# New order of the degree-ranked tiles, with the row buffers, scratch rows and overlaid regions of the large SBUF tensor resized to match

A Trainium2 kernel in raw Bass, reviewed for correctness before it was run.

## The reference

~~~python
import numpy as np
import jax
import jax.numpy as jnp
def _softmax(x, axis=-1):
    return jax.nn.softmax(x, axis=axis)
def _gelu(x):
    return jax.nn.gelu(x, approximate=True)
def _silu(x):
    return jax.nn.silu(x)
def _sigmoid(x):
    return jax.nn.sigmoid(x)
def _layernorm(x, axis=-1, eps=1e-05):
    m = jnp.mean(x, axis=axis, keepdims=True)
    v = jnp.var(x, axis=axis, keepdims=True)
    return (x - m) / jnp.sqrt(v + eps)
def _scatter_add(tgt, idx, src, axis=0):
    return tgt.at[idx].add(src)
def _segment_sum(src, seg, n):
    return jax.ops.segment_sum(src, seg, n)
kernel_name = 'mk_adj_preln_d4_adj_r2_58a23c'
def setup_inputs(seed: int=0):
    np.random.seed(seed)
    _w = jnp.asarray
    def _rec_inputs():
        import jax
        import jax.numpy as jnp
        _gk = jax.random.key(seed)
        x = -0.000929 + 1 * jax.random.normal(jax.random.fold_in(_gk, 1), (8, 2048, 64), jnp.float32)
        _a = jax.random.bernoulli(jax.random.fold_in(_gk, 2), 0.000976562, (2048, 2048))
        _a = jnp.logical_or(_a, jnp.swapaxes(_a, -1, -2))
        _a = jnp.logical_or(_a, jnp.eye(2048, dtype=bool))
        adj = _a.astype(jnp.int32)
        return (x, adj)
    x, adj = _rec_inputs()
    def _L0_gnn_setup():
        import jax, jax.numpy as jnp
        import numpy as np
        ALPHA = 0.2
        BN_EPS = 1e-05
        NEG_INF = -9000000000000000.0
        key = jax.random.key(seed)
        k1, k2, k3, k4 = jax.random.split(key, 4)
        B, N, Fin, Fout = (4, 2048, 64, 64)
        h = jax.random.normal(k1, (B, N, Fin), dtype=jnp.float32)
        adj = jax.random.randint(k2, (N, N), 0, 2, dtype=jnp.int32)
        gain = 1.414
        bW = gain * np.sqrt(6.0 / (Fin + Fout))
        W = jax.random.uniform(k3, (Fin, Fout), dtype=jnp.float32, minval=-bW, maxval=bW)
        ba = gain * np.sqrt(6.0 / (2 * Fout + 1))
        a = jax.random.uniform(k4, (2 * Fout, 1), dtype=jnp.float32, minval=-ba, maxval=ba)
        gamma = jnp.ones((N,), dtype=jnp.float32)
        beta = jnp.zeros((N,), dtype=jnp.float32)
        return {'h': h, 'adj': adj, 'W': W, 'a': a, 'gamma': gamma, 'beta': beta}
    _L0_gnn_all = _L0_gnn_setup()
    _L0_gnn_in = {k: v for k, v in _L0_gnn_all.items() if k in ('W', 'a', 'gamma', 'beta')}
    del _L0_gnn_all
    def _L1_gnn_setup():
        import jax, jax.numpy as jnp
        import numpy as np
        NEG = -1e+16
        LN_EPS = 1e-05
        def _gat_layer(h, mask, b):
            scores = jnp.einsum('...nd,...md->...nm', h, h)
            scores = jnp.where(mask, scores, NEG)
            attn = jax.nn.softmax(scores, axis=-1)
            return jnp.einsum('...nm,...md->...nd', attn, h) + b
        key = jax.random.key(seed)
        ks = jax.random.split(key, 6)
        B, N, C, H, D = (8, 1024, 64, 4, 64)
        x = jax.random.normal(ks[0], (B, N, C), dtype=jnp.float32)
        graph = jax.random.randint(ks[1], (N, N), 0, 2, dtype=jnp.int32)
        bnd_h = float(np.sqrt(6.0 / (C + D)))
        Wh = jax.random.uniform(ks[2], (H, D, C), jnp.float32, -bnd_h, bnd_h)
        bh = jnp.zeros((H, D), jnp.float32)
        bnd_o = float(np.sqrt(6.0 / (H * D + D)))
        Wo = jax.random.uniform(ks[3], (D, H * D), jnp.float32, -bnd_o, bnd_o)
        bo = jnp.zeros((D,), jnp.float32)
        gamma = jnp.ones((D,), jnp.float32)
        beta = jnp.zeros((D,), jnp.float32)
        return {'x': x, 'graph': graph, 'Wh': Wh, 'bh': bh, 'Wo': Wo, 'bo': bo, 'gamma': gamma, 'beta': beta}
    _L1_gnn_all = _L1_gnn_setup()
    _L1_gnn_in = {k: v for k, v in _L1_gnn_all.items() if k in ('Wh', 'bh', 'Wo', 'bo', 'gamma', 'beta')}
    del _L1_gnn_all
    def _L2_gnn_setup():
        import jax, jax.numpy as jnp
        import numpy as np
        B, N, C_IN, C_OUT = (8, 2048, 64, 64)
        NEG_INF = -9000000000000000.0
        LEAKY_SLOPE = 0.01
        key = jax.random.key(seed)
        kx, ka, kw, kq, kk = jax.random.split(key, 5)
        X = jax.random.normal(kx, (B, N, C_IN), dtype=jnp.float32)
        A = jax.random.randint(ka, (N, N), 0, 2, dtype=jnp.int32)
        def xavier(k, shape):
            fan_in, fan_out = shape
            bound = 1.414 * np.sqrt(6.0 / (fan_in + fan_out))
            return jax.random.uniform(k, shape, jnp.float32, -bound, bound)
        weight = xavier(kw, (C_IN, C_OUT))
        query = xavier(kq, (C_IN, C_OUT))
        key_p = xavier(kk, (C_IN, C_OUT))
        return {'X': X, 'A': A, 'weight': weight, 'query': query, 'key_p': key_p}
    _L2_gnn_all = _L2_gnn_setup()
    _L2_gnn_in = {k: v for k, v in _L2_gnn_all.items() if k in ('weight', 'query', 'key_p')}
    del _L2_gnn_all
    def _L3_gnn_setup():
        import jax, jax.numpy as jnp
        import numpy as np
        ALPHA = 0.2
        MASK_VAL = -9000000000000000.0
        B, N, FIN, FOUT = (8, 1024, 64, 64)
        key = jax.random.key(seed)
        k1, k2, k3, k4 = jax.random.split(key, 4)
        x = jax.random.normal(k1, (B, N, FIN), dtype=jnp.float32)
        adj = jax.random.randint(k2, (N, N), 0, 2, dtype=jnp.int32)
        W = jax.random.normal(k3, (FOUT, FIN), dtype=jnp.float32) * 0.1
        a = jax.random.normal(k4, (2 * FOUT, 1), dtype=jnp.float32) * 0.1
        return {'x': x, 'adj': adj, 'W': W, 'a': a}
    _L3_gnn_all = _L3_gnn_setup()
    _L3_gnn_in = {k: v for k, v in _L3_gnn_all.items() if k in ('W', 'a')}
    del _L3_gnn_all
    return {'x': x, 'adj': adj, 'L0_gnn_W': _L0_gnn_in['W'], 'L0_gnn_a': _L0_gnn_in['a'], 'L0_gnn_gamma': _L0_gnn_in['gamma'], 'L0_gnn_beta': _L0_gnn_in['beta'], 'L1_gnn_Wh': _L1_gnn_in['Wh'], 'L1_gnn_bh': _L1_gnn_in['bh'], 'L1_gnn_Wo': _L1_gnn_in['Wo'], 'L1_gnn_bo': _L1_gnn_in['bo'], 'L1_gnn_gamma': _L1_gnn_in['gamma'], 'L1_gnn_beta': _L1_gnn_in['beta'], 'L2_gnn_weight': _L2_gnn_in['weight'], 'L2_gnn_query': _L2_gnn_in['query'], 'L2_gnn_key_p': _L2_gnn_in['key_p'], 'L3_gnn_W': _L3_gnn_in['W'], 'L3_gnn_a': _L3_gnn_in['a']}
def reference(x, adj, L0_gnn_W, L0_gnn_a, L0_gnn_gamma, L0_gnn_beta, L1_gnn_Wh, L1_gnn_bh, L1_gnn_Wo, L1_gnn_bo, L1_gnn_gamma, L1_gnn_beta, L2_gnn_weight, L2_gnn_query, L2_gnn_key_p, L3_gnn_W, L3_gnn_a):
    import jax
    import jax.numpy as jnp
    def _L0_gnn_ref(h, adj, W, a, gamma, beta):
        import jax, jax.numpy as jnp
        import numpy as np
        ALPHA = 0.2
        BN_EPS = 1e-05
        NEG_INF = -9000000000000000.0
        N = adj.shape[0]
        Fout = W.shape[1]
        dk = jnp.asarray(N, h.dtype) ** 0.5
        Wh = jnp.einsum('bnf,fo->bno', h, W)
        Wh1 = Wh @ a[:Fout]
        Wh2 = Wh @ a[Fout:]
        e = (Wh1 + jnp.swapaxes(Wh2, 1, 2)) / dk
        e = jax.nn.leaky_relu(e, negative_slope=ALPHA)
        scores = jnp.where(adj[None] > 0, e, NEG_INF)
        attention = jax.nn.softmax(scores, axis=2)
        h_prime = jnp.einsum('bij,bjo->bio', attention, Wh)
        mean = h_prime.mean(axis=(0, 2), keepdims=True)
        var = h_prime.var(axis=(0, 2), keepdims=True)
        h_prime = gamma[None, :, None] * (h_prime - mean) * jax.lax.rsqrt(var + BN_EPS) + beta[None, :, None]
        out = h_prime + h
        return jax.nn.elu(out)
    def _L1_gnn_ref(x, graph, Wh, bh, Wo, bo, gamma, beta):
        import jax, jax.numpy as jnp
        import numpy as np
        NEG = -1e+16
        LN_EPS = 1e-05
        def _gat_layer(h, mask, b):
            scores = jnp.einsum('...nd,...md->...nm', h, h)
            scores = jnp.where(mask, scores, NEG)
            attn = jax.nn.softmax(scores, axis=-1)
            return jnp.einsum('...nm,...md->...nd', attn, h) + b
        B, N, C = x.shape
        H, D, _ = Wh.shape
        mask = graph + jnp.eye(N, dtype=graph.dtype) > 0
        h = jnp.einsum('bnc,hdc->bhnd', x, Wh)
        out_h = _gat_layer(h, mask[None, None], bh[None, :, None, :])
        cat = jnp.transpose(out_h, (0, 2, 1, 3)).reshape(B, N, H * D)
        z = jax.nn.leaky_relu(cat, negative_slope=0.2)
        h2 = jnp.einsum('bnk,dk->bnd', z, Wo)
        out2 = _gat_layer(h2, mask[None], bo)
        z2 = jax.nn.leaky_relu(out2, negative_slope=0.2)
        mu = jnp.mean(z2, axis=-1, keepdims=True)
        var = jnp.mean(jnp.square(z2 - mu), axis=-1, keepdims=True)
        out = (z2 - mu) * jax.lax.rsqrt(var + LN_EPS) * gamma + beta
        return out
    def _L2_gnn_ref(X, A, weight, query, key_p):
        import jax, jax.numpy as jnp
        import numpy as np
        B, N, C_IN, C_OUT = (8, 2048, 64, 64)
        NEG_INF = -9000000000000000.0
        LEAKY_SLOPE = 0.01
        n = X.shape[1]
        idx = jnp.arange(n)
        adj = A.at[idx, idx].set(1)
        out = jnp.einsum('bni,io->bno', X, weight)
        q = jnp.einsum('bni,io->bno', X, query)
        k = jnp.einsum('bni,io->bno', X, key_p)
        att = jnp.einsum('bnd,bmd->bnm', q, k)
        att = jax.nn.leaky_relu(att, LEAKY_SLOPE)
        att = jnp.where(adj[None, :, :] > 0, att, NEG_INF)
        att = jax.nn.softmax(att, axis=-1)
        return jnp.einsum('bnm,bmo->bno', att, out)
    def _L3_gnn_ref(x, adj, W, a):
        import jax, jax.numpy as jnp
        import numpy as np
        ALPHA = 0.2
        MASK_VAL = -9000000000000000.0
        B, N, FIN, FOUT = (8, 1024, 64, 64)
        h = jnp.einsum('bnf,of->bno', x, W)
        f_out = h.shape[-1]
        a1 = a[:f_out, 0]
        a2 = a[f_out:, 0]
        e_i = h @ a1
        e_j = h @ a2
        e = jax.nn.leaky_relu(e_i[:, :, None] + e_j[:, None, :], negative_slope=ALPHA)
        e = jnp.where(adj[None, :, :] > 0, e, MASK_VAL)
        attention = jax.nn.softmax(e, axis=2)
        h_prime = jnp.einsum('bij,bjo->bio', attention, h)
        return jax.nn.relu(h_prime)
    h = jnp.maximum(_layernorm(x, axis=-1), 0.0)
    x = x + _L0_gnn_ref(h, adj, L0_gnn_W, L0_gnn_a, L0_gnn_gamma, L0_gnn_beta)
    h = jnp.maximum(_layernorm(x, axis=-1), 0.0)
    x = x + _L1_gnn_ref(h, adj, L1_gnn_Wh, L1_gnn_bh, L1_gnn_Wo, L1_gnn_bo, L1_gnn_gamma, L1_gnn_beta)
    h = jnp.maximum(_layernorm(x, axis=-1), 0.0)
    x = x + _L2_gnn_ref(h, adj, L2_gnn_weight, L2_gnn_query, L2_gnn_key_p)
    h = jnp.maximum(_layernorm(x, axis=-1), 0.0)
    x = x + _L3_gnn_ref(h, adj, L3_gnn_W, L3_gnn_a)
    return x
_drawn_inputs = setup_inputs
def setup_inputs(seed=0):
    import zlib
    import numpy as np
    out = dict(_drawn_inputs(seed))
    spreads = {'L0_gnn_gamma': (1.0, 0.2),
     'L0_gnn_beta': (0.0, 0.1),
     'L1_gnn_bh': (0.0, 0.1),
     'L1_gnn_bo': (0.0, 0.1),
     'L1_gnn_gamma': (1.0, 0.2),
     'L1_gnn_beta': (0.0, 0.1)}
    factors = {'L0_gnn_a': 8.0, 'L3_gnn_a': 4.889}
    for name, (base, spread) in spreads.items():
        noise = np.random.default_rng([zlib.crc32(name.encode()), seed]).standard_normal(out[name].shape)
        drawn = base * np.exp(spread * noise) if base else spread * noise
        out[name] = jnp.asarray(drawn.astype(out[name].dtype))
    for name, factor in factors.items():
        out[name] = (out[name] * factor).astype(out[name].dtype)
    return out
~~~

## The kernel before

This version passed the check below.

Parts that the change does not touch are left out, as marked.

~~~python
import concourse.bass as bass
from concourse import mybir
from contextlib import ExitStack
F32 = mybir.dt.float32
F16 = mybir.dt.float16
I32 = mybir.dt.int32
ALU = mybir.AluOpType
ACT = mybir.ActivationFunctionType
AX = mybir.AxisListType
P = 128
B, N, D = 8, 2048, 64
NT = N // P
E = B * D
HEADS = 4
EPS = 1e-5
NEG = -9e15
DK = float(N) ** 0.5
NL = 16
RW = D + 2
NI = 2 + 2 * NL + 1
BY_RANK = [13, 8, 7, 7, 6, 6, 5, 5, 5, 5, 4, 4, 4, 3, 3, 2]
PLACE_OF = [8, 4, 5, 6, 7, 9, 10, 11, 12, 13, 14, 15, 3, 2, 1, 0]
SLOTS = [BY_RANK[PLACE_OF.index(t)] for t in range(NT)]
NU = 5
UNITS = [dict(heads=1, w=RW, slope=0.2, factor=1.0 / DK, add=True),
         dict(heads=HEADS, w=D, slope=None, factor=1.0, add=False),
         dict(heads=1, w=D, slope=None, factor=1.0, add=False),
         dict(heads=1, w=D, slope=0.01, factor=1.0, add=False),
         dict(heads=1, w=RW, slope=0.2, factor=1.0, add=True)]
NRB = 4
ROWBUF = [max(SLOTS[i::NRB]) * RW * B for i in range(NRB)]
AHEAD = 2
CHUNK = 6
NWB = 3
NSC = 3
NHR = 4
NPS = 4
JOB_AT = [0, NT, NT * (HEADS + 1), NT * (HEADS + 2), NT * (HEADS + 3)]
def job(u, t, h=0):
    return JOB_AT[u] + UNITS[u]["heads"] * t + h
def chunks(t):
    K = SLOTS[t]
    n = -(-K // CHUNK)
    return [(K * c // n, K * (c + 1) // n - K * c // n) for c in range(n)]
def act_part(u, n):
    return max(1, n // 4) if UNITS[u]["add"] else n // 3 if u in (1, 2) else n // 2
CHUNK_OF = {}
ACT_SIGNALS = {}
CHUNKS_BY, ACT_BY = [], []
def count_chunks():
    act = 0
    for u, un in enumerate(UNITS):
        for t in range(NT):
            if un["add"]:
                act += 1
            else:
                for h in range(un["heads"]):
                    for c, (_, n) in enumerate(chunks(t)):
                        CHUNK_OF[u, t, h, c] = len(CHUNK_OF)
                        act += act_part(u, n) > 0
                        ACT_SIGNALS[u, t, h, c] = act
            CHUNKS_BY.append(len(CHUNK_OF))
            ACT_BY.append(act)
count_chunks()
def last_chunk(u, t, h=0):
    return CHUNK_OF[u, t, h, len(chunks(t)) - 1]
TURN_OF = {(0, t): t for t in range(NT)}
for m in range(-1, NT + 10):
    for what, t in (("own", m + 1), ("next", m - 6)):
        if 0 <= t < NT:
            TURN_OF[what, t] = len(TURN_OF)
def gathered_by(g):
    return 16 * sum(SLOTS[i % NT] - 1 for i in range(g % NRB, g + 1, NRB))
def heads_job(j):
    return divmod(j, HEADS) if 0 <= j < NT * HEADS else None
H2 = -1
FAR_UNITS = ([dict(layer=0, keys=0, values=0, own=0, w=RW, slope=0.2, factor=1.0 / DK, add=True)]
             + [dict(layer=1, keys=h, values=h, own=h, w=D, slope=None, factor=1.0, add=False)
                for h in range(HEADS)]
             + [dict(layer=1, keys=H2, values=H2, own=None, w=D, slope=None, factor=1.0, add=False)]
             + [dict(layer=2, keys=0, values=1, own=2, w=D, slope=0.01, factor=1.0, add=False)]
             + [dict(layer=3, keys=0, values=0, own=0, w=RW, slope=0.2, factor=1.0, add=True)])
PROJ = [(1, RW), (HEADS, D), (3, D), (1, RW)]
BRANCHES = [[0], [1, 2, 3, 4, 5], [6], [7]]
NST, NOT = 4, 3
LAG = {0: 3, HEADS + 1: 4, HEADS + 2: 1}
PREP = 5
def stored_by(layer, slot):
    return 16 * len(range(slot, 4 * NT * (layer + 1), NST))
def far_steps(u):
    return NT + (LAG[u] + PREP - 1 if u in LAG else 5)
NV = 32
INFO_PARTS = [(0, 8), (8, 14), (14, NT)]
ROWS_ENDED = {5: [0], 6: [1], 7: [2], 8: [3], 9: [4, 5], 10: [6], 11: [7], 12: [8], 13: [9, 10], 14: [11],
              15: [12, 13, 14, 15]}
def program(nc, x, adj, L0_W, L0_a, L0_gamma, L0_beta, L1_Wh, L1_bh, L1_Wo, L1_bo, L1_gamma, L1_beta,
            L2_weight, L2_query, L2_key, L3_W, L3_a, out):
    xs = nc.dram_tensor("xs", (N, E), F32, kind="Internal").ap()
    info = nc.dram_tensor("info", (N, NI), F32, kind="Internal").ap()
    tabs = [nc.dram_tensor(f"tab{l}", (PROJ[l][0] * N, B * PROJ[l][1]), F32, kind="Internal").ap() for l in range(4)]
    h1_rows = nc.dram_tensor("h1_rows", (N, E), F32, kind="Internal").ap()
    h2_table = nc.dram_tensor("h2_table", (N, E), F32, kind="Internal").ap()
    h3_rows = nc.dram_tensor("h3_rows", (N, E), F32, kind="Internal").ap()
    finished = nc.dram_tensor("finished", (N, E), F32, kind="Internal").ap()
    tables = [tabs[0], h1_rows, h2_table, h3_rows, tabs[3]]
    ctx = ExitStack()
    with ctx:
        def sb(name, shape, dt=F32):
            return ctx.enter_context(nc.sbuf_tensor(name, shape, dt))
        def sem(name):
            return ctx.enter_context(nc.semaphore(name))
        big_w = 48512
        big = sb("big", [P, big_w])
        def taker(start):
            at = [start]
            def take(width):
                at[0] += width
                assert at[0] <= big_w, at[0]
                return big[:, at[0] - width:at[0]]
            return take
        X = big[:, 0:NT * E].rearrange("p (t e) -> p t e", t=NT)
        take = taker(NT * E)
        rowbuf = [take(w) for w in ROWBUF]
        wide_at = NT * E + sum(ROWBUF)
        wide = take(NWB * CHUNK * E)
        wbuf = wide.rearrange("p (i k e) -> p i k e", i=NWB, k=CHUNK)
        H0 = wide[:, 0:NT * E].rearrange("p (t e) -> p t e", t=NT)
        prod = take(CHUNK * E)
        work_at = wide_at + (NWB + 1) * CHUNK * E
        work = take(10 * E).rearrange("p (s e) -> p s e", s=10)
        sqn = take(2 * E).rearrange("p (s e) -> p s e", s=2)
        hring = take(NHR * E).rearrange("p (s e) -> p s e", s=NHR)
        nstage = take(NPS * 4 * RW).rearrange("p (s e) -> p s e", s=NPS)
        sc = take(NSC * BY_RANK[0] * B * HEADS).rearrange("p (s e) -> p s e", s=NSC)
        sc2 = take(BY_RANK[0] * B)
        hTo, aT, zA, zB = (work[:, 2 * i:2 * i + 2, :] for i in range(4))
        hT3 = zA
        no, na = work[:, 0:4, :], work[:, 4:6, :]
        take = taker(NT * E)
        mask = take(NT * N // 2).bitcast(F16).rearrange("p (t n) -> p t n", t=NT)
        wload = take(16 * D)
        XR = H0
        take = taker(wide_at + NT * E)
        ranked = take(N // 2).bitcast(F16)
        take = taker(wide_at + NT * E)
        later = take(4 * E // 2).bitcast(F16).rearrange("p (q s) -> p q s", q=4)
        triangle = take(2 * E).rearrange("p (i s) -> p i s", i=2)
        before, ones16 = (take(P // 2).bitcast(F16) for _ in range(2))
        onehot = take(E // 2).bitcast(F16)
        counts = take(E // 2).bitcast(F16)
        spread = take(N // 2).bitcast(F16).rearrange("p (t j) -> p t j", t=NT)
        classes, classi = take(NV), take(NV).bitcast(I32)
        take = taker(work_at)
        adjt = take(3 * N).bitcast(I32).rearrange("p (s n) -> p s n", s=3)
        places = take(N // 2).bitcast(F16)
        lists = take(NT * NL).rearrange("p (t k) -> p t k", t=NT)
        XI = take(NT * NI).rearrange("p (t e) -> p t e", t=NT)
        ones = take(P)
        cand = take(64).rearrange("p (i c) -> p i c", i=2)
        take = taker(work_at + 10 * E + 6 * E + NPS * 4 * RW)
        turned_w = take(3 * P).rearrange("p (i c) -> p i c", i=3)
        wqk = take(2 * P).rearrange("p (i c) -> p i c", i=2)
        abc = take(4 * D).rearrange("p (l o) -> p l o", l=2)
        valid = take(NT * NL).rearrange("p (t k) -> p t k", t=NT)
        junk = take(P)
        wtmp = take(D)
        xT, sqT, rT = work[:, 0:2, :], work[:, 2:4, :], work[:, 4:8, :]
        take = taker(NT * E)
        far_H = take(NT * E).rearrange("p (t e) -> p t e", t=NT)
        far_out = take(NT * E).rearrange("p (t e) -> p t e", t=NT)
        far_rows = [take(NT * RW) for _ in range(3)]
        far_kT, far_qT, far_e, far_pT, far_bias = (take(N) for _ in range(5))
        far_adj = take(N).bitcast(I32)
        stage = take(NST * E).rearrange("p (s e) -> p s e", s=NST)
        ot = take(NOT * E).rearrange("p (s e) -> p s e", s=NOT)
        aux = take(2 * E).rearrange("p (s e) -> p s e", s=2)
        hT = take(2 * E).rearrange("p (s e) -> p s e", s=2)
        sq = take(E)
        far_q, other = take(P), take(P)
        far_pairs = [take(2 * NT).rearrange("p (t c) -> p t c", c=2) for i in range(2)]
        ident = sb("ident", [P, P])
        WB = [sb("WB0", [P, 1, 2, RW]), sb("WB1", [P, HEADS, 2, D]), sb("WB2", [P, 3, 2, D]),
              sb("WB3", [P, 1, 2, RW])]
        WoB = sb("WoB", [P, HEADS, 2, D])
        MB = sb("MB", [P, HEADS + 1, 2, D])
        bh = sb("bh", [P, 2 * HEADS])
        rows64 = sb("rows64", [P, 3, D])
        centring = sb("centring", [P, P])
        averaging = sb("averaging", [P, P])
        SI = sb("SI", [P, NT, NI])
        mx = sb("mx", [P, 2, B * HEADS])
        stats = sb("stats", [P, 4, NT * B])
        sd = sb("sd", [P, NT * B])
        bn = sb("bn", [P, 2, 16])
        ln = sb("ln", [P, 4, 2 * B])
        epsc = sb("epsc", [P, 1])
        far_sum = sb("far_sum", [P, 3])
        small = sb("small", [P, 16, NT])
        flag = sb("flag", [P, 1], I32)
        placei = sb("placei", [P, NT], I32)
        iot = sb("iot", [P, NT], I32)
        gbias = SI[:, :, 2 + NL:2 + 2 * NL]
        gidx = SI[:, :, 2:2 + NL].bitcast(I32)
        gamma = SI[:, :, 0:1]
        beta = SI[:, :, 1:2]
        node = SI[:, :, 2 + 2 * NL:].bitcast(I32)
        PS = ctx.enter_context(nc.psum_tensor("PS", [P, 8 * 512], F32))
        def bank(i, n=1):
            return PS[:, i * 512:(i + n) * 512]
        tps = [bank(0), bank(1)]
        pps = [bank(2), bank(3), bank(4), bank(5)]
        wps = [bank(6), bank(7)]
        proj = pps[0:2] + wps
        C_BANK = [0, 1, 6]
        adj_loaded = [sem(f"adj_loaded{i}") for i in range(3)]
        adj_used = sem("adj_used")
        x_in = sem("x_in")
        w_in = sem("w_in")
        iota_made = sem("iota_made")
        ident_made = sem("ident_made")
        consts_made = sem("consts_made")
        triangle_made = sem("triangle_made")
        triangle_cast = sem("triangle_cast")
        onehot_made = sem("onehot_made")
        tiles_counted = sem("tiles_counted")
        counts_made = sem("counts_made")
        rank_summed = sem("rank_summed")
        place_made = sem("place_made")
        spread_made = sem("spread_made")
        places_summed = sem("places_summed")
        places_made = sem("places_made")
        places_cast = sem("places_cast")
        lists_made = sem("lists_made")
        info_scattered = sem("info_scattered")
        xc_made = sem("xc_made")
        xc_squared = sem("xc_squared")
        xvar_made = sem("xvar_made")
        xvar_logged = sem("xvar_logged")
        xvar_rooted = sem("xvar_rooted")
        h0_made = sem("h0_made")
        h0_turned = sem("h0_turned")
        bad_made = sem("bad_made")
        bad_summed = sem("bad_summed")
        flag_made = sem("flag_made")
        ordered = sem("ordered")
        w_turned = sem("w_turned")
        wqk_made = sem("wqk_made")
        w_multiplied = sem("w_multiplied")
        w_copied = sem("w_copied")
        w_terms = sem("w_terms")
        w_built = sem("w_built")
        order_done = sem("order_done")
        after_order = sem("after_order")
        scattered = sem("scattered")
        info_loaded = sem("info_loaded")
        x_part_loaded = [sem(f"x_part_loaded{i}") for i in range(4)]
        var_logged = sem("var_logged")
        bn_logged = sem("bn_logged")
        bn_affine = sem("bn_affine")
        z_logged = sem("z_logged")
        turned = sem("turned")
        turn_freed = sem("turn_freed")
        hrow_stored = [sem(f"hrow_stored{i}") for i in range(NHR)]
        half_stored = [sem(f"half_stored{i}") for i in range(NPS)]
        half_projected = sem("half_projected")
        half_staged = sem("half_staged")
        gathered = [sem(f"gathered{i}") for i in range(NRB)]
        self_loaded = [sem(f"self_loaded{i}") for i in range(NRB)]
        own_turned = sem("own_turned")
        ownT_made = sem("ownT_made")
        q_made = sem("q_made")
        q_used = sem("q_used")
        scored = sem("scored")
        exped = sem("exped")
        normed = sem("normed")
        dve_weighed = sem("dve_weighed")
        pool_weighed = sem("pool_weighed")
        act_weighed = sem("act_weighed")
        chunk_summed = sem("chunk_summed")
        summed = sem("summed")
        aggT_made = sem("aggT_made")
        z_made = sem("z_made")
        z_out = sem("z_out")
        z_added = sem("z_added")
        wo_summed = sem("wo_summed")
        h2_out = sem("h2_out")
        x_added = sem("x_added")
        beta_added = sem("beta_added")
        sum_used = sem("sum_used")
        o_scaled = sem("o_scaled")
        o_affine = sem("o_affine")
        o_relu = sem("o_relu")
        x1_added = sem("x1_added")
        mean_made = sem("mean_made")
        centred = sem("centred")
        squared = sem("squared")
        var_made = sem("var_made")
        sd_made = sem("sd_made")
        h_made = sem("h_made")
        h_turned = sem("h_turned")
        hT_made = sem("hT_made")
        attended = sem("attended")
        bn_made = sem("bn_made")
        bn_rooted = sem("bn_rooted")
        elu_in = sem("elu_in")
        elu_exped = sem("elu_exped")
        z_mean = sem("z_mean")
        z_centred = sem("z_centred")
        z_squared = sem("z_squared")
        z_var = sem("z_var")
        z_rooted = sem("z_rooted")
        x_final = sem("x_final")
        put_in_order = sem("put_in_order")
        out_stored = sem("out_stored")
        x_loaded = sem("x_loaded")
        z_leaky = sem("z_leaky")
        projected = sem("projected")
        staged = sem("staged")
        stage_stored = [sem(f"stage_stored{i}") for i in range(NST)]
        h2_stored = sem("h2_stored")
        z_turned = sem("z_turned")
        zT_made = sem("zT_made")
        wo_made = sem("wo_made")
        wo_out = sem("wo_out")
        h2_summed = sem("h2_summed")
        z_inverse = sem("z_inverse")
        z_affine = sem("z_affine")
        x1_made = sem("x1_made")
        f_sum_used = sem("f_sum_used")
        far_loaded = sem("far_loaded")
        far_adj_loaded = sem("far_adj_loaded")
        far_source = sem("far_source")
        far_turned = sem("far_turned")
        far_kT_made = sem("far_kT_made")
        far_q_made = sem("far_q_made")
        far_bias_made = sem("far_bias_made")
        far_scored = sem("far_scored")
        far_masked = sem("far_masked")
        far_p_turned = sem("far_p_turned")
        far_pT_made = sem("far_pT_made")
        far_summed = sem("far_summed")
        dve_done_far = [scored, normed, dve_weighed, q_used, sum_used, x_added, x1_added, o_scaled]
        block = ctx.enter_context(nc.Block())
        ADJ = adj.rearrange("(t p) n -> p t n", p=P)
        def bd(ap):
            return ap.rearrange("p (b d) -> p b d", d=D)
        def over_d(ap, n):
            return ap.unsqueeze(2).to_broadcast([P, n, D])
        def feature(r):
            return rows64[:, r, :].unsqueeze(1).to_broadcast([P, B, D])
        def width(u):
            return UNITS[u]["w"] * B
        def rows_of(u, t):
            return rowbuf[t % NRB][:, 0:SLOTS[t] * width(u)].rearrange("p (k e) -> p k e", e=width(u))
        def scores(u, t):
            nh, K = UNITS[u]["heads"], SLOTS[t]
            return sc[:, t % NSC, 0:nh * K * B].rearrange("p (h k b) -> p h k b", h=nh, k=K)
        def q_half(hp, h):
            lo = 4 + 2 * hp
            return bank(lo, 2).rearrange("p (q g c) -> p q g c", q=4, g=2)[:, :, h % 2, :]
# ... lines 361 to 370 left out
        def rows_written(engine, u):
            if u in (0, 4):
                for i in range(NPS):
                    engine.wait_ge(half_stored[i], 16 * (2 * NT // NPS) * (1 if u == 0 else 2))
            else:
                for i in range(NHR):
# ... lines 377 to 404 left out
        def _(sp):
# ... lines 406 to 412 left out
            def store_halves(l, t):
                if 0 <= t < NT:
                    for q in range(2):
                        m = 2 * (NT * (l // 3) + t) + q
                        sp.wait_ge(half_staged, m + 1)
                        sp.dma_start(tabs[l][t * P:(t + 1) * P, q * 4 * RW:(q + 1) * 4 * RW], nstage[:, m % NPS, :])\
                          .then_inc(half_stored[m % NPS], 16)
            sp.wait_ge(scattered, 16 * NT)
            for i in range(4):
# ... lines 422 to 467 left out
            def far_away():
# ... lines 469 to 477 left out
                sp.wait_ge(ordered, 1)
                for i in range(NPS):
                    sp.wait_ge(half_stored[i], 16 * (2 * NT // NPS))
                for t in range(NT):
                    sp.dma_start(X[:, t, :].rearrange("p (b d) -> p b d", b=B),
# ... lines 483 to 684 left out
        def _(act):
# ... lines 686 to 742 left out
            def halves(l, t, parts):
                if 0 <= t < NT:
                    for q in parts:
                        m = 2 * (NT * (l // 3) + t) + q
                        act.wait_ge(half_projected, m + 1)
                        if m >= NPS:
                            act.wait_ge(half_stored[m % NPS], 16 * (m // NPS))
                        b = bank(4 + q) if l == 0 else bank(7 - 6 * q)
                        act.activation(nstage[:, m % NPS, :], b[:, 0:4 * RW], ACT.Copy).then_inc(half_staged, 1)
            for s in range(NT + 6):
                halves(0, s - 5, (0, 1))
# ... lines 754 to 771 left out
            def near():
# ... lines 773 to 793 left out
                def exp(u, t):
                    if 0 <= t < NT:
                        act.wait_ge(scored, NT * u + t + 1)
                        S = sc[:, t % NSC, 0:UNITS[u]["heads"] * SLOTS[t] * B]
# ... lines 798 to 1012 left out
        def _(pe):
# ... lines 1014 to 1064 left out
            def half(l, t, q, hT_):
# ... lines 1066 to 1069 left out
                for i in range(2):
                    mm = pe.matmul(b[:, i * 2 * RW:(i + 1) * 2 * RW], hT_[:, (2 * q + i) * P:(2 * q + i + 1) * P],
                                   blocks(WB[l][:, 0, :, :]), start=True, stop=True)
                mm.then_inc(half_projected, 1)
# ... lines 1074 to 1101 left out
            def near():
                def add_up(u, t, h=0):
# ... lines 1104 to 1109 left out
                    if UNITS[u]["add"]:
# ... lines 1111 to 1113 left out
                        K = SLOTS[t]
# ... lines 1115 to 1333 left out
        def _(dve):
# ... lines 1335 to 1384 left out
            run(dve.tensor_reduce(rank, earlier.rearrange("p (v t) -> p t v", v=NV), AX.X, ALU.add))
            run(dve.tensor_scalar(place, rank, float(P * PLACE_OF[0]), None, ALU.add))
            for r in range(1, NT):
                further = PLACE_OF[r] - PLACE_OF[r - 1] - 1
                if further:
                    run(dve.tensor_scalar(tmp, rank, float(P * r), float(P * further), ALU.is_ge, ALU.mult))
# ... lines 1391 to 1433 left out
            def near():
# ... lines 1435 to 1484 left out
                def add_terms(u, t):
                    if 0 <= t < NT:
                        K = SLOTS[t]
# ... lines 1488 to 1800 left out
W_LOADS = 16 * (2 * (4 + 2 + 3) + 2 + 2 + 3)
_INS = ['x', 'adj', 'L0_gnn_W', 'L0_gnn_a', 'L0_gnn_gamma', 'L0_gnn_beta', 'L1_gnn_Wh', 'L1_gnn_bh', 'L1_gnn_Wo',
        'L1_gnn_bo', 'L1_gnn_gamma', 'L1_gnn_beta', 'L2_gnn_weight', 'L2_gnn_query', 'L2_gnn_key_p', 'L3_gnn_W',
        'L3_gnn_a']
def kernel(**inputs):
# ... lines 1806 to 1811 left out
    for name in _INS:
        a = _np.ascontiguousarray(inputs[name])
        arrays[f"in_{name}"] = a
        args.append(nc.dram_tensor(f"in_{name}", a.shape, _mybir.dt.from_np(a.dtype), kind="ExternalInput").ap())
    args.append(nc.dram_tensor("out_0", (B, N, D), _mybir.dt.float32, kind="ExternalOutput").ap())
# ... lines 1817 to 1820 left out
~~~

## The change

The sixteen degree-ranked tiles are placed so that slot counts rise gradually to the 13-slot tile in the middle and fall gradually after it. Gathers and chunk work then change smoothly from tile to tile. The fourth row buffer has to hold eight slots instead of six, which costs 1056 words per partition. That space comes from cutting `work` to the eight rows its named views use, and `big_w` grows by 32 words.

~~~diff
--- before.py
+++ after.py
@@ -18,9 +18,9 @@
 NL = 16
 RW = D + 2
 NI = 2 + 2 * NL + 1
 BY_RANK = [13, 8, 7, 7, 6, 6, 5, 5, 5, 5, 4, 4, 4, 3, 3, 2]
-PLACE_OF = [8, 4, 5, 6, 7, 9, 10, 11, 12, 13, 14, 15, 3, 2, 1, 0]
+PLACE_OF = [8, 7, 6, 9, 5, 10, 3, 4, 11, 12, 2, 13, 14, 1, 15, 0]
 SLOTS = [BY_RANK[PLACE_OF.index(t)] for t in range(NT)]
 NU = 5
 UNITS = [dict(heads=1, w=RW, slope=0.2, factor=1.0 / DK, add=True),
          dict(heads=HEADS, w=D, slope=None, factor=1.0, add=False),
@@ -108,9 +108,9 @@
         def sb(name, shape, dt=F32):
             return ctx.enter_context(nc.sbuf_tensor(name, shape, dt))
         def sem(name):
             return ctx.enter_context(nc.semaphore(name))
-        big_w = 48512
+        big_w = 48544
         big = sb("big", [P, big_w])
         def taker(start):
             at = [start]
             def take(width):
@@ -126,9 +126,9 @@
         wbuf = wide.rearrange("p (i k e) -> p i k e", i=NWB, k=CHUNK)
         H0 = wide[:, 0:NT * E].rearrange("p (t e) -> p t e", t=NT)
         prod = take(CHUNK * E)
         work_at = wide_at + (NWB + 1) * CHUNK * E
-        work = take(10 * E).rearrange("p (s e) -> p s e", s=10)
+        work = take(8 * E).rearrange("p (s e) -> p s e", s=8)
         sqn = take(2 * E).rearrange("p (s e) -> p s e", s=2)
         hring = take(NHR * E).rearrange("p (s e) -> p s e", s=NHR)
         nstage = take(NPS * 4 * RW).rearrange("p (s e) -> p s e", s=NPS)
         sc = take(NSC * BY_RANK[0] * B * HEADS).rearrange("p (s e) -> p s e", s=NSC)
@@ -156,9 +156,9 @@
         lists = take(NT * NL).rearrange("p (t k) -> p t k", t=NT)
         XI = take(NT * NI).rearrange("p (t e) -> p t e", t=NT)
         ones = take(P)
         cand = take(64).rearrange("p (i c) -> p i c", i=2)
-        take = taker(work_at + 10 * E + 6 * E + NPS * 4 * RW)
+        take = taker(work_at + 8 * E + 6 * E + NPS * 4 * RW)
         turned_w = take(3 * P).rearrange("p (i c) -> p i c", i=3)
         wqk = take(2 * P).rearrange("p (i c) -> p i c", i=2)
         abc = take(4 * D).rearrange("p (l o) -> p l o", l=2)
         valid = take(NT * NL).rearrange("p (t k) -> p t k", t=NT)
~~~

## The check

The check is the build for the chip, then a run in the instruction-level simulator with its race detector on. The run must end, and the outputs must be finite and agree with the reference within bounds. The ways it can end:

A. it passes
B. a data race: two accesses to the same memory (SBUF, PSUM or DRAM) that nothing orders, a PSUM bank conflict among them
C. a semaphore race: a wait that different increments can meet, or an increment or clear that is not ordered with a wait and can change what the wait sees
D. deadlock or hang: instructions wait on each other for ever, whether the build finds the cycle, the simulator stops, or the run times out
E. NaN or inf turns up in an output or on the way
F. wrong values: finite, but they differ from the reference by more than the check allows
G. a read of memory that was never written or still holds another tile's data, or an access out of bounds
H. the build refuses the kernel: no space, an operand or instruction that the hardware rules do not allow, or a check of the builder such as low-precision accumulation
I. the chip stops the program with an error

## The review, before the run

**Permutation.** The new `PLACE_OF` contains 0 to 15 once each. `SLOTS` becomes [2,3,4,5,5,6,7,8,13,7,6,5,5,4,4,3], sum 87 as before. The DVE place code telescopes to `rank + P*(PLACE_OF[r]-r)`. Negative `further` values are fine, and all the numbers are small integers, exact in fp32. Safe.

**Counts.** `CHUNK_OF`, `ACT_SIGNALS`, `gathered_by` and `last_chunk` all derive from `SLOTS`. The multiset of slot counts is unchanged, so the totals per unit hold. No chunk exceeds `CHUNK` = 6. Nothing visible hard-codes the old order. `ROWS_ENDED` and `INFO_PARTS` are fixed tables, but nothing shown ties them to `PLACE_OF`.

**Row buffers.** The maxima are 13, 7, 7, 8 against 13, 7, 7, 6, so 35·528 = 18480 words and `wide_at` = 26672. `mask` plus `wload` ends at 25600, still below `wide_at`.

**Size.** `work_at` = 38960, `work` ends at 43056, `sqn` at 44080, `hring` at 46128, `nstage` at 47184, `sc` at 48432 and `sc2` at 48536. That fits 48544. The overlay from `turned_w` to `wtmp` starts at 47184 and ends at 48528, so it still lies over `sc`/`sc2`. The far layout ends at 46496. All declared SBUF tensors come to about 212.4 kB per partition, just inside 208 KiB.

**`work` rows.** `hTo`, `aT`, `zA`, `zB`, `no`, `na`, `xT`, `sqT` and `rT` stay within rows 0 to 7. No visible view uses rows 8 and 9.

**Overlay at `work_at`.** This is the place that deserves the least trust. The ordering-phase `take = taker(work_at)` is unchanged, while the buffers beneath it moved down by 1024 words. Offsets from `work_at`:

- `adjt` 0–6144, `places` 6144–7168, `lists` 7168–7424, `XI` 7424–7984, `ones` 7984–8112, `cand` 8112–8176.
- Before: `hring` 6144–8192, `nstage` 8192–9248. The overlay ended 16 words short of `nstage`.
- After: `hring` 5120–7168, `nstage` 7168–8224. Its slots start at 7168, 7432, 7696 and 7960.

So `lists`, `XI`, `ones` and `cand` now lie wholly inside `nstage`. The two rows no view named were padding that kept the overlay clear of it. `hring` as a neighbour was harmless if, as its name and `hrow_stored` suggest, it first carries rows of later layers.

`nstage` is live early. In ACT's prelude, `for s in range(NT + 6): halves(0, s - 5, (0, 1))` writes it with `act.activation(nstage[:, m % NPS, :], ...)`, and SP's `store_halves` reads it into `tabs[0]`. This precedes `near()`, and `far_away()` also waits on `half_stored`, so both paths use it.

The visible guards in `halves` are `half_projected` and, from `m >= NPS`, `half_stored`. Neither orders ACT after list building on DVE, after the `info` scatter out of `XI`, or after a matmul reading `ones`. The earlier layout kept these regions and `nstage` disjoint, and put the weight scratch beyond `nstage`. That fits layer-0 projection overlapping list building, with `ROWS_ENDED` steps 5 to 15 in the same range as the `s - 5` projection steps.

The first halves, m = 0 and 1, cover offsets 7168–7696: all of `lists` and nearly half of `XI`. Slot 3 covers `ones` and `cand`. The Trainium skill, "Trainium Architecture — The Big Picture", says engines run independently unless a semaphore orders them. An ACT write against a DVE write, or against the scatter's read, is then a race. Without a detector the damage would be wrong neighbour indices, biases or fallback flag.

What could save it is a left-out wait placing every layer-0 half after `info_scattered` and the last use of `ones`. The old layout had no need of such a wait, and the diff adds none.

**Other overlaps.** `adjt` and `places` still lie over `work`, `sqn` and `hring`, as before in different proportions; first uses there look late enough. PSUM banks, dtypes and numerics are untouched.

Chances: A 11%, B 75%, C 1%, D 2%, E 1%, F 5%, G 2%, H 2%, I 1%.

Forecast: B

## The result

The version failed with a data race.

~~~text
RaceCondition: Single-core race (core 0)
WRITE(big) without proper synchronization with prior op READ(big) which is DVE instruction #191, but this WRITE is only synchronized with DVE instructions through #184.
Prior Instruction I-18060 : DVE MatchReplace wait:S[order_done]>=149 out=[dt.float32@big_set+47104:[[48544, 128], [1, 32]]] in=[dt.float32@big_set+46224:[[48544, 128], [1, 8]], dt.float32@big_set+47072:[[48544, 128], [1, 32]]] imm_value=0.0  update:S[order_done]++1
Current Instruction I-4713 : ACT Activation wait:S[half_projected]>=1 out=[dt.float32@big_set+46128:[[48544, 128], [1, 264]]] in=[dt.float32@PS_set+2048:[[4096, 128], [1, 264]], 0, 1, 0] func=ActivationFunctionType.Copy  update:S[half_staged]++1
~~~

## The repair

A later version passed the same check. Against the failing version:

~~~diff
--- before.py
+++ after.py
@@ -124,21 +124,21 @@
         wide_at = NT * E + sum(ROWBUF)
         wide = take(NWB * CHUNK * E)
         wbuf = wide.rearrange("p (i k e) -> p i k e", i=NWB, k=CHUNK)
         H0 = wide[:, 0:NT * E].rearrange("p (t e) -> p t e", t=NT)
         prod = take(CHUNK * E)
         work_at = wide_at + (NWB + 1) * CHUNK * E
         work = take(8 * E).rearrange("p (s e) -> p s e", s=8)
         sqn = take(2 * E).rearrange("p (s e) -> p s e", s=2)
         hring = take(NHR * E).rearrange("p (s e) -> p s e", s=NHR)
-        nstage = take(NPS * 4 * RW).rearrange("p (s e) -> p s e", s=NPS)
         sc = take(NSC * BY_RANK[0] * B * HEADS).rearrange("p (s e) -> p s e", s=NSC)
         sc2 = take(BY_RANK[0] * B)
+        nstage = take(NPS * 4 * RW).rearrange("p (s e) -> p s e", s=NPS)
         hTo, aT, zA, zB = (work[:, 2 * i:2 * i + 2, :] for i in range(4))
         hT3 = zA
         no, na = work[:, 0:4, :], work[:, 4:6, :]
         take = taker(NT * E)
         mask = take(NT * N // 2).bitcast(F16).rearrange("p (t n) -> p t n", t=NT)
         wload = take(16 * D)
         XR = H0
         take = taker(wide_at + NT * E)
         ranked = take(N // 2).bitcast(F16)
@@ -151,23 +151,22 @@
         spread = take(N // 2).bitcast(F16).rearrange("p (t j) -> p t j", t=NT)
         classes, classi = take(NV), take(NV).bitcast(I32)
         take = taker(work_at)
         adjt = take(3 * N).bitcast(I32).rearrange("p (s n) -> p s n", s=3)
         places = take(N // 2).bitcast(F16)
         lists = take(NT * NL).rearrange("p (t k) -> p t k", t=NT)
         XI = take(NT * NI).rearrange("p (t e) -> p t e", t=NT)
         ones = take(P)
         cand = take(64).rearrange("p (i c) -> p i c", i=2)
-        take = taker(work_at + 8 * E + 6 * E + NPS * 4 * RW)
+        valid = take(NT * NL).rearrange("p (t k) -> p t k", t=NT)
         turned_w = take(3 * P).rearrange("p (i c) -> p i c", i=3)
         wqk = take(2 * P).rearrange("p (i c) -> p i c", i=2)
         abc = take(4 * D).rearrange("p (l o) -> p l o", l=2)
-        valid = take(NT * NL).rearrange("p (t k) -> p t k", t=NT)
         junk = take(P)
         wtmp = take(D)
         xT, sqT, rT = work[:, 0:2, :], work[:, 2:4, :], work[:, 4:8, :]
         take = taker(NT * E)
         far_H = take(NT * E).rearrange("p (t e) -> p t e", t=NT)
         far_out = take(NT * E).rearrange("p (t e) -> p t e", t=NT)
         far_rows = [take(NT * RW) for _ in range(3)]
         far_kT, far_qT, far_e, far_pT, far_bias = (take(N) for _ in range(5))
         far_adj = take(N).bitcast(I32)
~~~

## Which parts matter

Each of these was run through the same check:

- only the part of the repair at lines 133 to 136 (from `nstage = take(NPS * 4 * RW).rearrange("p (s e) -> p s e", s=NPS)`) of the failing version: failed with a data race ("RaceCondition: Single-core race (core 0) / WRITE(big) without proper synchronization with prior op READ(big) that updates half_stored2 to 16, but this WRITE only waited on half_stored2 >= 0. The prior op is SDMA packets on HWDGE queue of SP (qSPDynamicHW) engines 0,1,2,3,4,5,6,7,8,9,10,11,12,13,14,15 (#38 on engine 0). / Prior Instruction I-107 :  SP DMACopy wait:S[half_staged]>=3 out=[dt.float32@tab0_set+67584:[[528, 128], [1, 264]]] in=[dt.float32@big_set+48008:[[48544, 128], [1, 264]]] queue=qSPDynamicHW mode=Copy oob_is_err=True cce_op=AluOpType.bypa")
- only the part of the repair at lines 160 to 160 (from `take = taker(work_at + 8 * E + 6 * E + NPS * 4 * RW)`) of the failing version: was refused by the build ("AssertionError: 48672 /   line 1817, in kernel: program(nc, *args) /   line 165, in program: junk = take(P)")
- the repair without its part at lines 133 to 136 (from `nstage = take(NPS * 4 * RW).rearrange("p (s e) -> p s e", s=NPS)`) of the failing version: failed with a data race, as before
- the repair without its part at lines 164 to 164 (from `valid = take(NT * NL).rearrange("p (t k) -> p t k", t=NT)`) of the failing version: was refused by the build ("AssertionError: 48672 /   line 1817, in kernel: program(nc, *args) /   line 165, in program: junk = take(P)")

## Why

**The fault.** `work` was cut from ten rows to eight, while the ordering-phase region that starts at the same `take = taker(work_at)` kept its length. `hring` and `nstage` follow `work` and so moved 1024 words closer to `work_at`.

In the failing version `work_at` is 38960. From there `lists` is 46128–46384, `XI` ends at 46944, `ones` at 47072 and `cand` at 47136. `nstage` is 46128–47184, so all four views lie inside it. Before the change `nstage` started 8192 words past `work_at` and the region ended at 8176, so they were apart.

**The message.** The current instruction is ACT's Copy from PSUM offset 2048, which is `bank(4)`, under `half_projected>=1`. By `act.wait_ge(half_projected, m + 1)` that is m = 0, hence l = 0, t = 0, q = 0, in the trip s = 5 of `halves(0, s - 5, (0, 1))`. It writes slot 0 of `nstage`, 46128–46392.

The prior instruction is DVE's MatchReplace. Its operands at 47072 and 47104 are the two halves of `cand`. Its 8-word input at 46224 is 96 words into `lists`, the first eight entries of list 6. Those words lie in slot 0.

ACT is ordered after DVE only through #184, and this read is #191. `half_projected` speaks for the PE's projection and does not reach this read in the list building. For m = 0 the `half_stored` wait is skipped too, and it concerns only the previous store of the slot.

**The repair.** Moving `nstage` after `sc2` puts it at 47480–48536, with `sc` at 46128–47376 and `sc2` up to 47480. `lists`, `XI`, `ones` and `cand` now lie over `sc`. This removes the reported overlap. Leaving the move out fails with a data race as before, so it is necessary.

It is not enough. The move alone leaves the old scratch from 47184: `abc` at 47824–48080 and `valid` at 48080–48336. That run raced on the store that reads 48008, slot 2 of the moved `nstage`. Slot 2 overlaps only the tail of `abc` and most of `valid` among the named views. The text is cut off before the writer.

In the passing version nearly all of `abc` lies under slot 2 and the rest under slot 3, without complaint. `valid` is therefore the likely culprit.

The repair takes `valid` right after `cand`, at 47136–47392, below `nstage`. Deleting the second `taker` lets the weight scratch follow directly, from 47392 to 48480. The old `valid` line must go as well. If it stays, the space is counted twice, `abc` ends at 48288, `valid` at 48544, and `junk` reaches the `AssertionError: 48672`.

All three parts belong together. They separate the storage of unordered users, which is a cure and not a silencing. `nstage` still overlaps `turned_w`, `wqk`, `abc`, `junk` and `wtmp`, and the detector accepts that.

`PLACE_OF`, the eight-row `work` and `big_w = 48544` are kept by the repair and pass. The new order enters this fault through the larger row buffers, which created the need for space.

**Not settled.** The evidence does not show what DVE #184 is, who wrote slot 2 in the partial run, or which waits order `nstage` after the weight scratch.

## On a chip

It could do harm. The engines run independently unless a semaphore orders them (the Trainium skill, "Trainium Architecture — The Big Picture"), so ACT could overwrite `lists` with projected values before DVE has read them and give wrong neighbour lists. This rests on that page and on the overlapping addresses; no chip run is shown.

## The review in hindsight

The forecast was right, and so was the place. The deciding step was to write both layouts as offsets from `work_at`: "So `lists`, `XI`, `ones` and `cand` now lie wholly inside `nstage`." From there it asked what orders the two users and found that the guards in `halves`, `half_projected` and `half_stored`, do not cover "list building on DVE". It also named the first halves, m = 0 and 1, as covering "all of `lists`". The tool reports the first of these, m = 0, against a read of `lists`.

It listed the collision as an ACT write against a DVE write or the scatter's read, whereas the reported access is a DVE read inside list building. That does not change the argument.

The review placed the scratch from `turned_w` to `wtmp` over `sc`/`sc2` and left it there, which was correct for the failing version. That `valid` appears to have a different lifetime from its neighbours became important once `nstage` was moved.

## What to carry to other kernels

When a buffer in a hand-laid SBUF region shrinks, recompute the address range of every overlay that starts at the same base, because rows no view names may be what keeps a longer overlay off the next buffer. For each new overlap, find the wait that orders the two users. Do the same for the repair: moving one buffer can put it on other scratch, as the move of `nstage` alone showed. Group scratch by when it is last used.
